# Adapter, conditioned attention, feed-forward, rotation and a mixture of eight experts

A Trainium2 kernel in raw Bass, and a series of changes to it. Each change is traced through the code, then its result is given.

The kernel takes 2048 tokens in four chunks of 512 through a per-domain adapter, conditioned normalisation, biased attention, a feed-forward layer, a rotation and a gate. A last loop then runs eight experts over all kept tokens. A setup phase builds the conditioning vectors, and `cond_ready` releases the chunk loops on the gpsimd, scalar and tensor engines. Every engine has its own instruction stream, and semaphores wrapped in `Count` order them: `of(c, n)` is the threshold for step `n` of chunk `c`, and `free` marks a semaphore that starts one higher and gets one opening increment. Eight PSUM banks are shared by all stages, the gpsimd engine copies each chunk's `h3` into `h3_all` for the experts, and `acc` collects the output that the sync engine stores.

## The inputs

The reference program's inputs, by name, type and shape:

~~~text
x: float32 [32, 64, 256]
itok_B_0_15: int32 [32]
itok_B_34_63: int32 [32]
fside_Bx16xSxS_0: float32 [32, 16, 64, 64]
condB_theta: float32 [32]
condB_phi: float32 [32]
itok_B_6_14: int32 [32]
mask_Bx1xSxS_bk0: bool [32, 1, 64, 64]
L0_cond_down_W: float32 [64, 256]
L0_cond_down_b: float32 [64]
L0_cond_up_W: float32 [256, 64]
L0_cond_up_b: float32 [256]
L0_cond_expert_W: float32 [16, 64, 64]
L0_cond_expert_b: float32 [16, 64]
L0_cond_domain_emb: float32 [16, 64]
L0_cond_ln_gamma: float32 [256]
L0_cond_ln_beta: float32 [256]
L1_cond_W_ada: float32 [256, 512]
L1_cond_b_ada: float32 [512]
L1_cond_Wq: float32 [256, 256]
L1_cond_bq: float32 [256]
L1_cond_Wk: float32 [256, 256]
L1_cond_bk: float32 [256]
L1_cond_Wv: float32 [256, 256]
L1_cond_bv: float32 [256]
L1_cond_Wo: float32 [256, 256]
L1_cond_bo: float32 [256]
L1_cond_W1: float32 [256, 1024]
L1_cond_b1: float32 [1024]
L1_cond_W2: float32 [1024, 256]
L1_cond_b2: float32 [256]
L1_cond_g2: float32 [256]
L1_cond_beta2: float32 [256]
L3_cond_ln_g: float32 [256]
L3_cond_ln_b: float32 [256]
L3_cond_subj_emb: float32 [32, 64]
L3_cond_hyp_w1: float32 [64, 128]
L3_cond_hyp_b1: float32 [128]
L3_cond_hyp_w2: float32 [128, 128]
L3_cond_hyp_b2: float32 [128]
L3_cond_sty_w1: float32 [128, 64]
L3_cond_sty_b1: float32 [64]
L3_cond_sty_w2: float32 [64, 512]
L3_cond_sty_b2: float32 [512]
L3_cond_router_w: float32 [256, 8]
L3_cond_exp_w1: float32 [8, 256, 1024]
L3_cond_exp_b1: float32 [8, 1024]
L3_cond_exp_w2: float32 [8, 1024, 256]
L3_cond_exp_b2: float32 [8, 256]
~~~

## The kernel

This version passes the check below. Parts that the changes do not touch are left out, as marked.

~~~python
from contextlib import ExitStack
import numpy as np
import concourse.bass as bass
import concourse.mybir as mybir
F32 = mybir.dt.float32
I32 = mybir.dt.int32
U8 = mybir.dt.uint8
ALU = mybir.AluOpType
ACT = mybir.ActivationFunctionType
AX = mybir.AxisListType
P = 128
B, S, D = 32, 64, 256
N = B * S
A = 64
NDOM = 16
H, HD = 16, 16
FF = 1024
E = 8
NSUB, SE, SH = 32, 64, 128
CT = 512
NCH = N // CT
CB = CT // S
TT = CT // P
NT = N // P
KD = D // P
KF = FF // P
HALF_PI = float(np.pi / 2)
INV_2PI = float(1.0 / (2 * np.pi))
ROUND = 12582912.0
TWO_PI_PARTS = (6.28125, 0.0019350051879882812, 3.0199159819460083e-07)
MASKED = -1.0e30
RSQRT_SEED = 1597463007.0
class Count:
    def __init__(self, sem, per, start):
        self.sem, self.per, self.start = sem, per, start
    def of(self, c, n):
        return c * self.per + n + self.start
def build(nc, t, out):
    with ExitStack() as ctx:
        def sb(name, shape, dt=F32):
            return ctx.enter_context(nc.sbuf_tensor(name, shape, dt))
        def sem(name):
            return ctx.enter_context(nc.semaphore(name))
        def count(name, per):
            return Count(sem(name), per, 0)
        def free(name, per):
            return Count(sem(name), per, 1)
        bank = [ctx.enter_context(nc.psum_tensor(f"bank{i}", [P, 512], F32)) for i in range(8)]
        ident = sb("ident", [P, P])
        iota_p = sb("iota_p", [P, 1])
        iota_e = sb("iota_e", [P, E])
        parity = sb("parity", [P, 2])
        freqs = sb("freqs", [P, 1])
        down_w = sb("down_w", [P, KD, A])
        down_b = sb("down_b", [A, 1])
        up_w = sb("up_w", [A + 1, D])
# ... lines 57 to 190 left out
        setup_pe, setup_act = sem("setup_pe"), sem("setup_act")
        zeroed = sem("zeroed")
        dom_ready, w_in = sem("dom_ready"), sem("w_in")
        cond_ready = sem("cond_ready")
        mask_ready = sem("mask_ready")
        x_f_in, x_t_in = count("x_f_in", 16), count("x_t_in", 16)
        bias_in = [count(f"bias_in{u}", 16) for u in range(2)]
        w_sel_ready = count("w_sel_ready", 1)
        w_step = count("w_step", 2)
        down_done, hid_ready = free("down_done", 1), count("hid_ready", 1)
        expert_done, hid2_ready = free("expert_done", 1), count("hid2_ready", 1)
        up_done, y_ready = count("up_done", 2), free("y_ready", 2)
        xn1_ready, turn1_done = count("xn1_ready", 1), count("turn1_done", 2)
        ada_scaled, x1_ready = count("ada_scaled", 2), count("x1_ready", 2)
        q_done, q_ready = count("q_done", 2), count("q_ready", 2)
        k_done, k0_ready, k1_ready = count("k_done", 2), count("k0_ready", 1), count("k1_ready", 1)
        v_done, v0_ready, v1_ready = count("v_done", 2), count("v0_ready", 2), count("v1_ready", 2)
        bias_masked = [count(f"bias_masked{u}", 4) for u in range(2)]
        score_done = [count(f"score_done{u}", 4) for u in range(2)]
        biased = [free(f"biased{u}", 4) for u in range(2)]
        max_ready = [count(f"max_ready{u}", 1) for u in range(2)]
        shifted = [count(f"shifted{u}", 1) for u in range(2)]
        exp_ready = [count(f"exp_ready{u}", 1) for u in range(2)]
        inv_ready = [count(f"inv_ready{u}", 1) for u in range(2)]
        prob_ready = [count(f"prob_ready{u}", 1) for u in range(2)]
        prob_turned = [count(f"prob_turned{u}", 4) for u in range(2)]
        p_f_ready = [count(f"p_f_ready{u}", 4) for u in range(2)]
        ctx_done = [count(f"ctx_done{u}", 1) for u in range(2)]
        ctx_ready = [count(f"ctx_ready{u}", 2) for u in range(2)]
        wo_done, x2_ready = free("wo_done", 2), count("x2_ready", 2)
        x2b_ready = count("x2b_ready", 1)
        xn2_ready, turn2_done, h_ready = count("xn2_ready", 1), count("turn2_done", 2), count("h_ready", 2)
        ff1_done, ff_ready = count("ff1_done", KF), free("ff_ready", KF)
        ff2_done, x3_ready = count("ff2_done", 2), free("x3_ready", 2)
        rot_step, odd_ready = count("rot_step", 2), count("odd_ready", 1)
        xn3_ready, turn3_done, h0_ready = count("xn3_ready", 1), count("turn3_done", 2), free("h0_ready", 2)
        h3_ready, h3_kept = count("h3_ready", 1), free("h3_kept", 1)
        logit_done, gap_ready, gap_exp = count("logit_done", 1), count("gap_ready", 1), count("gap_exp", 1)
        gate_ready, gate_turned, gate_f_ready = count("gate_ready", 1), count("gate_turned", 1), count("gate_f_ready", 1)
        b2_done, acc_ready = count("b2_done", 2), free("acc_ready", 2)
        VEC_STEPS = 91
        vec_step = count("vec_step", VEC_STEPS)
        moe_in = [sem(f"moe_in{j}") for j in range(2)]
        m1_done, mh_ready = count("m1_done", 2 * NCH * KF), free("mh_ready", 2 * NCH * KF)
        m2_done, m_acc = free("m2_done", 2 * NCH * 2), free("m_acc", 2 * NCH * 2)
        out_done = sem("out_done")
        early = [
            (ident, t["ident"]), (iota_p, t["iota_p"]), (down_w, t["down_w"].rearrange("(k p) a -> p k a", p=P)),
            (down_b, t["down_b"]), (up_w, t["up_w"]), (dom_emb, t["dom_emb"]), (exp_b, t["exp_b"]),
            (gamma0, t["gamma0"].broadcast_to([P, D])), (beta0, t["beta0"].broadcast_to([P, D])),
            (dom_i, t["dom_i"].broadcast_to([P, B])),
        ]
        cond = [
            (freqs, t["freqs"]), (time_i, t["time_i"].broadcast_to([P, B])), (sub_i, t["sub_i"].broadcast_to([P, B])),
# ... lines 245 to 259 left out
        N_EARLY, N_COND, N_MAIN = 16 * len(early), 16 * len(cond), 16 * len(main)
        block = ctx.enter_context(nc.Block())
        @block.sync
        def _(sp):
            for dst, src in early:
                sp.dma_start(dst[:], src).then_inc(early_in, 16)
            for dst, src in cond:
                sp.dma_start(dst[:], src).then_inc(cond_in, 16)
            sp.wait_ge(dom_ready, 1)
            with sp.Fori(0, B) as b:
                e = sp.value_load(dom_at[0:1, bass.ds(b, 1)], min_val=0, max_val=NDOM - 1)
                sp.dma_start(w_all[:, bass.ds(b, 1), :], t["exp_w"][bass.ds(e, 1), :, :]
                             .rearrange("e a o -> a e o")).then_inc(w_in, 16)
            with sp.Fori(0, NCH) as c:
                sp.wait_ge(down_done.sem, down_done.of(c, 0))
                sp.dma_start(x_f[:], t["x_f"].rearrange("(k p) n -> p k n", p=P)[:, :, bass.ds(c * CT, CT)]
                             ).then_inc(x_f_in.sem, 16)
                sp.wait_ge(y_ready.sem, y_ready.of(c, 0))
                sp.dma_start(x_t[:], t["x_t"].rearrange("(n p) d -> p n d", p=P)[:, bass.ds(c * TT, TT), :]
                             ).then_inc(x_t_in.sem, 16)
                for u in range(2):
                    sp.wait_ge(biased[u].sem, biased[u].of(c, 0))
                    sp.dma_start(bias[u][:].rearrange("p r a h k -> p (r a h k)"),
                                 t["bias"][bass.ds(c * 2 + u, 1), :, :].rearrange("s p n -> (s p) n")
                                 ).then_inc(bias_in[u].sem, 16)
            with sp.Fori(0, E // 2) as i:
                for j in range(2):
                    sp.wait_ge(m2_done.sem, m2_done.of(i, 0))
                    sp.wait_ge(ctx_done[1].sem, ctx_done[1].of(NCH, 0))
                    sp.wait_ge(biased[j].sem, biased[j].of(NCH, 0))
                    sp.dma_start(moe_w1[j][:], t["moe_w1"][bass.ds(i * 2 + j, 1), :, :]
                                 .rearrange("e (k p) f -> p (e k) f", p=P)).then_inc(moe_in[j], 16)
                    sp.dma_start(moe_w2[j][:], t["moe_w2"][bass.ds(i * 2 + j, 1), :, :]
                                 .rearrange("e (k p) d -> p (e k) d", p=P)).then_inc(moe_in[j], 16)
            sp.wait_ge(m_acc.sem, m_acc.of(E // 2, 0))
            sp.dma_start(out.rearrange("(n p) d -> p n d", p=P), acc[:]).then_inc(out_done, 16)
            sp.wait_ge(out_done, 16)
        @block.gpsimd
        def _(pool):
            for free_at_first in (h3_kept,):
                pool.sem_inc(free_at_first.sem, 1)
            for dst, src in main:
                pool.dma_start(dst[:], src).then_inc(main_in, 16)
            pool.wait_ge(cond_in, N_COND)
            pool.tensor_scalar(mask_add[:], mask_u8[:], MASKED, None, ALU.mult).then_inc(mask_ready, 1)
            pool.wait_ge(w_in, 16 * B)
            pool.wait_ge(mask_ready, 1)
            pool.wait_ge(setup, SETUP_DOM)
            pool.wait_ge(cond_ready, 1)
            pool.wait_ge(main_in, N_MAIN)
            with pool.Fori(0, NCH) as c:
                pool.wait_ge(expert_done.sem, expert_done.of(c, 0))
                pool.tensor_tensor(w_sel[:], w_all[:, bass.ds(c * CB, CB), :],
                                   valid[0:A, bass.ds(c * CB, CB)].unsqueeze(2).broadcast_to([A, CB, A]),
                                   ALU.mult).then_inc(w_step.sem, 1)
                pool.tensor_tensor(w_id[:], ident[0:A, 0:A].unsqueeze(1).broadcast_to([A, CB, A]),
                                   invalid[0:A, bass.ds(c * CB, CB)].unsqueeze(2).broadcast_to([A, CB, A]),
                                   ALU.mult).then_inc(w_step.sem, 1)
                pool.wait_ge(w_step.sem, w_step.of(c, 2))
# ... lines 319 to 326 left out
                for k in range(KD):
                    pool.wait_ge(ada_scaled.sem, ada_scaled.of(c, k + 1))
                    if k == 0:
                        pool.wait_ge(wo_done.sem, wo_done.of(c, 0))
                    pool.tensor_tensor(
                        x1[:, k, :].rearrange("p (b s) -> p b s", s=S),
# ... lines 333 to 340 left out
                for u in range(2):
                    pool.wait_ge(inv_ready[u].sem, inv_ready[u].of(c, 1))
                    v = sc[u][:].rearrange("p r a h k -> p (r a h) k")
                    pool.tensor_tensor(v, v, sc_inv[u][:].unsqueeze(2).broadcast_to([P, 32, S]),
                                       ALU.mult).then_inc(prob_ready[u].sem, 1)
                pool.wait_ge(x2_ready.sem, x2_ready.of(c, 2))
                pool.wait_ge(x3_ready.sem, x3_ready.of(c, 0))
                pool.tensor_tensor(x2b[:], x2[:], b2[:].unsqueeze(1).broadcast_to([P, TT, D]),
                                   ALU.add).then_inc(x2b_ready.sem, 1)
                pool.wait_ge(x3_ready.sem, x3_ready.of(c, 2))
                pool.wait_ge(acc_ready.sem, acc_ready.of(c, 0))
                v3 = x3[:].rearrange("p n (i a e) -> p n i a e", a=2, e=2)
                v4 = x4[:].rearrange("p n (i a e) -> p n i a e", a=2, e=2)
# ... lines 354 to 356 left out
                sn = sn.unsqueeze(2).broadcast_to([P, TT, S, 2])
                pool.tensor_tensor(rot[2][:], v3[:, :, :, :, 1], cs, ALU.mult).then_inc(rot_step.sem, 1)
                pool.tensor_tensor(rot[3][:], v3[:, :, :, :, 0], sn, ALU.mult).then_inc(rot_step.sem, 1)
                pool.wait_ge(rot_step.sem, rot_step.of(c, 2))
                pool.tensor_tensor(v4[:, :, :, :, 1], rot[2][:], rot[3][:], ALU.subtract).then_inc(odd_ready.sem, 1)
                pool.wait_ge(h3_ready.sem, h3_ready.of(c, 1))
                pool.tensor_copy(h3_all[:, :, bass.ds(c * CT, CT)], h3[:]).then_inc(h3_kept.sem, 1)
        @block.scalar
        def _(act):
            for free_at_first in (h0_ready, ff_ready, mh_ready):
                act.sem_inc(free_at_first.sem, 1)
            act.wait_ge(setup, SETUP_ANGLES)
            act.activation(sin_t[:], angle[:], ACT.Sin).then_inc(setup_act, 1)
            act.activation(cos_t[:], cos_in[:], ACT.Sin).then_inc(setup_act, 1)
            act.wait_ge(setup_act, 2)
            act.activation(emb[:, 0, :], sin_t[:, 0:B], ACT.Silu).then_inc(setup_act, 1)
            act.activation(emb[:, 1, :], cos_t[:, 0:B], ACT.Silu).then_inc(setup_act, 1)
            act.wait_ge(setup, SETUP_ABS)
            act.activation(soft[:, 1], soft[:, 0], ACT.Exp).then_inc(setup_act, 1)
            act.wait_ge(setup, SETUP_ABS + 1)
            act.activation(soft[:, 3], soft[:, 2], ACT.Ln).then_inc(setup_act, 1)
            act.wait_ge(main_in, N_MAIN)
            act.wait_ge(cond_ready, 1)
            with act.Fori(0, NCH) as c:
                act.wait_ge(down_done.sem, down_done.of(c, 1))
                act.activation(hid[:], bank[4][0:A, :], ACT.Gelu, bias=down_b[:, 0:1]).then_inc(hid_ready.sem, 1)
                for m in range(KD):
                    act.wait_ge(q_done.sem, q_done.of(c, m + 1))
# ... lines 385 to 411 left out
                for f in range(KF):
                    act.wait_ge(ff1_done.sem, ff1_done.of(c, f + 1))
                    act.activation(ff[:, f, :], bank[f % 4][:], ACT.Gelu_apprx_sigmoid,
                                   bias=b1[:, f:f + 1]).then_inc(ff_ready.sem, 1)
                for k in range(KD):
                    act.wait_ge(turn3_done.sem, turn3_done.of(c, k + 1))
                    act.activation(h0[:, k, :], bank[4 + k][:], ACT.Identity, bias=ln_b[:, k:k + 1],
                                   scale=ln_g[:, k:k + 1]).then_inc(h0_ready.sem, 1)
                act.wait_ge(gap_ready.sem, gap_ready.of(c, 1))
                act.activation(gap_e[:], gap[:], ACT.Exp).then_inc(gap_exp.sem, 1)
            with act.Fori(0, E // 2) as i:
                for j in range(2):
                    for n in range(NCH):
                        for f in range(KF):
                            at = (j * NCH + n) * KF + f + 1
                            act.wait_ge(m1_done.sem, m1_done.of(i, at))
                            act.nop(nofuse=True)
                            act.activation(moe_h[:, f, :], bank[f % 4][:], ACT.Relu,
                                           bias=moe_b1[:, bass.ds(i * 2 + j, 1), f]).then_inc(mh_ready.sem, 1)
        @block.vector
        def _(dve):
            for free_at_first in (y_ready, x3_ready, acc_ready, m_acc, biased[0], biased[1]):
                dve.sem_inc(free_at_first.sem, 1)
            done = [0]
            def step(ins):
                done[0] += 1
                ins.then_inc(setup, 1)
                dve.wait_ge(setup, done[0])
            dve.memset(v_bd[:], 0.0).then_inc(zeroed, 1)
            dve.memset(hid2[A:A + 1, :], 1.0).then_inc(zeroed, 1)
            dve.wait_ge(early_in, N_EARLY)
            step(dve.tensor_copy(dom_f[:], dom_i[:]))
            step(dve.tensor_scalar(dom_c[:], dom_f[:], 0.0, float(NDOM - 1), ALU.max, ALU.min))
            dve.tensor_copy(dom_at[:], dom_c[0:1, :]).then_inc(dom_ready, 1)
            step(dve.tensor_tensor(valid[:], dom_f[:], dom_c[:], ALU.is_equal))
            step(dve.tensor_scalar(hot_dom[:], dom_c[0:NDOM, :], iota_p[0:NDOM, 0:1], None, ALU.is_equal))
# ... lines 448 to 495 left out
            step(dve.tensor_tensor(gamma3[:], soft[:, 1], gamma3[:], ALU.subtract))
            step(dve.scalar_tensor_tensor(gamma3[:], sty[:, 0:KD, :], 0.0, gamma3[:], ALU.max, ALU.add))
            dve.wait_ge(setup_act, 6)
            step(dve.tensor_tensor(gamma3[:], gamma3[:], soft[:, 3], ALU.add))
            step(dve.tensor_scalar(gamma3[:], gamma3[:], 1e-8, None, ALU.add))
            dve.wait_ge(setup_pe, 7)
            for m in range(2 * KD):
                step(dve.tensor_scalar(ada[:, m, :], bank[6][:, B * m:B * m + B], b_ada[:, m:m + 1],
                                       1.0 if m < KD else 0.0, ALU.add, ALU.add))
            dve.drain().then_inc(cond_ready, 1)
            dve.wait_ge(main_in, N_MAIN)
            dve.wait_ge(setup_act, 6)
            dve.wait_ge(zeroed, 2)
            with dve.Fori(0, NCH) as c:
                n = [0]
                def vec(ins):
                    n[0] += 1
                    ins.then_inc(vec_step.sem, 1)
                    dve.wait_ge(vec_step.sem, vec_step.of(c, n[0]))
                def rsqrt(w, eps):
                    v, r, a, b = var[:, 0:w], rstd[:, 0:w], newton[:, 0:w], newton2[:, 0:w]
                    vec(dve.tensor_scalar(v, mv[:, 0:w, 1], eps, None, ALU.add))
                    vec(dve.tensor_scalar(r.bitcast(I32), v.bitcast(I32), -0.5, RSQRT_SEED, ALU.mult, ALU.add))
                    for _ in range(3):
                        vec(dve.scalar_tensor_tensor(a, r, -0.5, r, ALU.mult, ALU.mult))
                        vec(dve.tensor_tensor(b, a, v, ALU.mult))
                        vec(dve.scalar_tensor_tensor(r, b, 1.5, r, ALU.add, ALU.mult))
                def token_stats(z):
                    for i in range(TT):
                        ins = dve.bn_stats(stats[:, i, :], z[:, i, :])
                    vec(ins)
                    dve.nop(nofuse=True)
                    for i in range(TT):
                        ins = dve.bn_aggr(mv[:, i, :], stats[:, i, :])
                    vec(ins)
                    rsqrt(TT, 1e-5)
                def normalise(dst, z):
                    for i in range(TT):
                        ins = dve.tensor_scalar(dst[:, i, :], z[:, i, :], mv[:, i, 0:1], rstd[:, i:i + 1],
                                                ALU.subtract, ALU.mult)
                    return ins
                dve.wait_ge(expert_done.sem, expert_done.of(c, 1))
                dve.tensor_tensor(hid2[0:A, :].rearrange("p (b s) -> p b s", s=S),
                                  bank[5][0:A, :].rearrange("p (b s) -> p b s", s=S),
                                  add_o[:, bass.ds(c * CB, CB)].unsqueeze(2).broadcast_to([A, CB, S]),
                                  ALU.add).then_inc(hid2_ready.sem, 1)
                dve.wait_ge(x_t_in.sem, x_t_in.of(c, 16))
                for g in range(2):
                    dve.wait_ge(up_done.sem, up_done.of(c, g + 1))
                    dve.tensor_tensor(y[:, 2 * g:2 * g + 2, :], bank[6 + g][:].rearrange("p (n d) -> p n d", d=D),
                                      x_t[:, 2 * g:2 * g + 2, :], ALU.add).then_inc(y_ready.sem, 1)
                dve.wait_ge(y_ready.sem, y_ready.of(c, 2))
                token_stats(y)
                for i in range(TT):
# ... lines 550 to 587 left out
                for g in range(2):
                    dve.wait_ge(wo_done.sem, wo_done.of(c, g + 1))
                    dve.tensor_tensor(x2[:, 2 * g:2 * g + 2, :], bank[6 + g][:].rearrange("p (n d) -> p n d", d=D),
                                      bo[:].unsqueeze(1).broadcast_to([P, 2, D]), ALU.add).then_inc(x2_ready.sem, 1)
                dve.wait_ge(x2_ready.sem, x2_ready.of(c, 2))
                token_stats(x2)
                normalise(xn2, x2).then_inc(xn2_ready.sem, 1)
                for g in range(2):
                    dve.wait_ge(ff2_done.sem, ff2_done.of(c, g + 1))
                    dve.wait_ge(x2b_ready.sem, x2b_ready.of(c, 1))
                    dve.tensor_tensor(x3[:, 2 * g:2 * g + 2, :], bank[6 + g][:].rearrange("p (n d) -> p n d", d=D),
                                      x2b[:, 2 * g:2 * g + 2, :], ALU.add).then_inc(x3_ready.sem, 1)
                v3 = x3[:].rearrange("p n (i a e) -> p n i a e", a=2, e=2)
                v4 = x4[:].rearrange("p n (i a e) -> p n i a e", a=2, e=2)
# ... lines 602 to 604 left out
                sn = sn.unsqueeze(2).broadcast_to([P, TT, S, 2])
                dve.wait_ge(x3_ready.sem, x3_ready.of(c, 2))
                dve.tensor_tensor(rot[0][:], v3[:, :, :, :, 0], cs, ALU.mult)
                vec(dve.tensor_tensor(rot[1][:], v3[:, :, :, :, 1], sn, ALU.mult))
                vec(dve.tensor_tensor(v4[:, :, :, :, 0], rot[0][:], rot[1][:], ALU.add))
                dve.wait_ge(odd_ready.sem, odd_ready.of(c, 1))
                token_stats(x4)
                normalise(xn3, x4).then_inc(xn3_ready.sem, 1)
                dve.wait_ge(h0_ready.sem, h0_ready.of(c, 2))
                for k in range(KD):
                    for b in range(CB):
                        ins = dve.bn_stats(stats[:, k * CB + b, :], h0[:, k, S * b:S * b + S])
                vec(ins)
                dve.nop(nofuse=True)
                for i in range(KD * CB):
                    ins = dve.bn_aggr(mv[:, i, :], stats[:, i, :])
                vec(ins)
                rsqrt(KD * CB, 1e-8)
                vec(dve.tensor_tensor(in_a[:].rearrange("p (k b) -> p k b", k=KD),
                                      rstd[:].rearrange("p (k b) -> p k b", k=KD),
                                      gamma3[:, :, bass.ds(c * CB, CB)], ALU.mult))
                vec(dve.tensor_tensor(in_b[:], in_a[:], mv[:, :, 0], ALU.mult))
                vec(dve.tensor_tensor(in_b[:].rearrange("p (k b) -> p k b", k=KD),
                                      sty[:, KD:2 * KD, bass.ds(c * CB, CB)],
                                      in_b[:].rearrange("p (k b) -> p k b", k=KD), ALU.subtract))
                dve.wait_ge(h3_kept.sem, h3_kept.of(c, 0))
                for k in range(KD):
                    for b in range(CB):
                        i = k * CB + b
                        ins = dve.tensor_scalar(h3[:, k, S * b:S * b + S], h0[:, k, S * b:S * b + S],
                                                in_a[:, i:i + 1], in_b[:, i:i + 1], ALU.mult, ALU.add)
                ins.then_inc(h3_ready.sem, 1)
                ie = iota_e[:].unsqueeze(1).broadcast_to([P, TT, E])
                def wide(x):
                    return x[:].unsqueeze(2).broadcast_to([P, TT, E])
                def largest(top, hot, values):
                    vec(dve.tensor_reduce(top[:], values[:], AX.X, ALU.max))
                    vec(dve.tensor_tensor(cand[:], values[:], wide(top), ALU.is_equal))
                    vec(dve.scalar_tensor_tensor(cand[:], cand[:], -100.0, ie, ALU.mult, ALU.add))
                    vec(dve.tensor_reduce(first[:], cand[:], AX.X, ALU.min))
                    vec(dve.tensor_tensor(hot[:], cand[:], wide(first), ALU.is_equal))
# ... lines 646 to 661 left out
                for g in range(2):
                    dve.wait_ge(b2_done.sem, b2_done.of(c, g + 1))
                    dve.tensor_tensor(acc[:, bass.ds(c * TT + 2 * g, 2), :],
                                      bank[6 + g][:].rearrange("p (n d) -> p n d", d=D),
                                      x4[:, 2 * g:2 * g + 2, :], ALU.add).then_inc(acc_ready.sem, 1)
                assert n[0] == VEC_STEPS, n[0]
            dve.wait_ge(acc_ready.sem, acc_ready.of(NCH, 0))
            with dve.Fori(0, E // 2) as i:
                for j in range(2):
                    for n4 in range(NCH):
                        for g in range(2):
                            at = (j * NCH + n4) * 2 + g + 1
                            dve.wait_ge(m2_done.sem, m2_done.of(i, at))
                            for h in range(2):
                                tile = n4 * TT + 2 * g + h
                                ins = dve.scalar_tensor_tensor(
                                    acc[:, tile, :], bank[4 + g][:, 256 * h:256 * h + 256],
                                    gate_all[:, tile, bass.ds(i * 2 + j, 1)], acc[:, tile, :], ALU.mult, ALU.add)
                            ins.then_inc(m_acc.sem, 1)
        @block.tensor
        def _(pe):
            for free_at_first in (down_done, expert_done, wo_done, m2_done):
                pe.sem_inc(free_at_first.sem, 1)
            pe.wait_ge(early_in, N_EARLY)
            pe.wait_ge(setup, SETUP_DOM)
            pe.matmul(bank[0][0:A, 0:B], dom_emb[:], hot_dom[:], start=True, stop=False)
            pe.matmul(bank[0][0:A, 0:B], exp_b[:], hot_val[:], start=False, stop=True).then_inc(setup_pe, 1)
            pe.wait_ge(cond_in, N_COND)
            pe.wait_ge(setup, SETUP_SUB)
            pe.matmul(bank[1][0:SE, 0:B], subj_emb[:], hot_sub[:], start=True, stop=True).then_inc(setup_pe, 1)
            pe.wait_ge(setup, SETUP_SE)
            pe.matmul(bank[2][0:SH, 0:B], hyp_w1[:], se[:], start=True, stop=True).then_inc(setup_pe, 1)
            pe.wait_ge(setup, SETUP_SE + 1)
            pe.matmul(bank[3][0:SH, 0:B], hyp_w2[:], hyp1[:], start=True, stop=True).then_inc(setup_pe, 1)
            pe.wait_ge(setup, SETUP_SE + 2)
            pe.matmul(bank[4][0:SH // 2, 0:B], sty_w1[:], hyp2[:], start=True, stop=True).then_inc(setup_pe, 1)
            pe.wait_ge(setup, SETUP_SE + 3)
            for m in range(2 * KD):
                mm = pe.matmul(bank[5][:, B * m:B * m + B], sty_w2[:, P * m:P * m + P], sty1[:], start=True, stop=True)
# ... lines 701 to 706 left out
            mm.then_inc(setup_pe, 1)
            pe.wait_ge(main_in, N_MAIN)
            pe.wait_ge(cond_ready, 1)
            pe.wait_ge(zeroed, 2)
            with pe.Fori(0, NCH) as c:
                def turn(z, k, done):
                    for i in range(TT):
                        mm = pe.transpose(bank[4 + k][:, P * i:P * i + P], z[:, i, P * k:P * k + P], ident[:])
                    mm.then_inc(done.sem, 1)
                pe.wait_ge(x_f_in.sem, x_f_in.of(c, 16))
                pe.wait_ge(h0_ready.sem, h0_ready.of(c, 0))
                for k in range(KD):
                    mm = pe.matmul(bank[4][0:A, :], down_w[:, k, :], x_f[:, k, :], start=(k == 0), stop=(k == KD - 1))
                mm.then_inc(down_done.sem, 1)
                pe.wait_ge(hid_ready.sem, hid_ready.of(c, 1))
                pe.wait_ge(w_sel_ready.sem, w_sel_ready.of(c, 1))
                pe.nop(nofuse=True)
                for b in range(CB):
                    mm = pe.matmul(bank[5][0:A, S * b:S * b + S], w_sel[:, b, :], hid[:, S * b:S * b + S],
                                   start=True, stop=True)
                mm.then_inc(expert_done.sem, 1)
                pe.wait_ge(hid2_ready.sem, hid2_ready.of(c, 1))
                pe.wait_ge(acc_ready.sem, acc_ready.of(c, 0))
                for i in range(TT):
                    mm = pe.matmul(bank[6 + i // 2][:, D * (i % 2):D * (i % 2) + D], hid2[:, P * i:P * i + P], up_w[:],
                                   start=True, stop=True)
                    if i % 2:
                        mm.then_inc(up_done.sem, 1)
                pe.wait_ge(xn1_ready.sem, xn1_ready.of(c, 1))
                for k in range(KD):
                    turn(xn1, k, turn1_done)
                pe.wait_ge(x1_ready.sem, x1_ready.of(c, 2))
                pe.wait_ge(ff_ready.sem, ff_ready.of(c, 0))
                for base, w, done in ((0, wq, q_done), (2, wk, k_done)):
                    for m in range(KD):
# ... lines 742 to 744 left out
                        mm.then_inc(done.sem, 1)
                pe.wait_ge(y_ready.sem, y_ready.of(c, 2))
                for b in range(CB):
                    for s in range(2):
# ... lines 749 to 858 left out
            with pe.Fori(0, E // 2) as i:
                for j in range(2):
                    pe.wait_ge(moe_in[j], i * 32 + 32)
                    for n4 in range(NCH):
# ... lines 863 to 872 left out
                        for g in range(2):
# ... lines 874 to 878 left out
                            for h in range(2):
                                for f in range(KF):
                                    if g == 0 and h == 0:
                                        pe.wait_ge(mh_ready.sem, mh_ready.of(i, (j * NCH + n4) * KF + f + 1))
                                    tok = P * (2 * g + h)
                                    mm = pe.matmul(bank[4 + g][:, D * h:D * h + D], moe_h[:, f, tok:tok + P],
                                                   moe_w2[j][:, f, :], start=(f == 0), stop=(f == KF - 1))
                            mm.then_inc(m2_done.sem, 1)
SETUP_DOM = 6
SETUP_ANGLES = SETUP_DOM + 18
SETUP_SUB = SETUP_ANGLES + 3
SETUP_SE = SETUP_SUB + 4
SETUP_ABS = SETUP_SE + 8
def kernel(**inputs):
    import concourse.bacc as bacc
    from concourse.bass_utils import run_bass_kernel_spmd as run
    a = {k: np.ascontiguousarray(v) for k, v in inputs.items()}
    c_ = np.ascontiguousarray
    def cols(v):
        return c_(v.reshape(-1, P).T)
    def row(v):
        return v.reshape(1, -1)
    x = a["x"].reshape(N, D)
    bias = a["fside_Bx16xSxS_0"].reshape(B // 4, 2, 2, 2, 4, 2, S, S)
    bias = bias.transpose(0, 2, 6, 4, 1, 3, 5, 7).reshape(B // 4, P, 2048)
    mask = a["mask_Bx1xSxS_bk0"].reshape(NT, 2, S, S).transpose(1, 2, 0, 3).reshape(P, NT, S)
    wv = a["L1_cond_Wv"].reshape(D, H // 2, 2, HD).transpose(0, 2, 1, 3).reshape(D, D)
    th = np.stack([a["condB_theta"], a["condB_phi"]], -1).reshape(NT, 2, 2).transpose(1, 0, 2).reshape(2, 1, 2 * NT)
    angles = np.concatenate([np.zeros((P, B), np.float32), np.broadcast_to(th, (2, S, 2 * NT)).reshape(P, 2 * NT)], 1)
    half = D // 2
    freqs = np.exp(np.arange(half, dtype=np.float32) * np.float32(-np.log(10000.0) / (half - 1)))
    lane = np.arange(P)
    laid = {
        "x_f": x.T, "x_t": x, "bias": bias, "mask": mask, "angles": angles,
        "ident": np.eye(P, dtype=np.float32), "iota_p": lane.astype(np.float32).reshape(P, 1),
# ... lines 914 to 936 left out
    for name, v in laid.items():
        arrays[f"in_{name}"] = c_(v)
        tensors[name] = nc.dram_tensor(f"in_{name}", v.shape, mybir.dt.from_np(v.dtype), kind="ExternalInput").ap()
    out = nc.dram_tensor("out_x", (N, D), F32, kind="ExternalOutput").ap()
# ... lines 941 to 944 left out
~~~

## The check

Each version is built for the chip and then run in the instruction-level simulator with its race detector on. The run must end, and the outputs must be finite and agree with the reference within bounds. A version can fail by a data race (a PSUM bank conflict among them), a semaphore race, a deadlock, NaN or inf, wrong values, a read of memory that it has not written, or a refusal by the build. The simulator fills memory that was never written with NaN and refuses most reads of bytes that still belong to an earlier tile.

## Change 1, to the kernel above

~~~diff
--- before.py
+++ after.py
@@ -31,10 +31,10 @@
 MASKED = -1.0e30
 RSQRT_SEED = 1597463007.0
 class Count:
-    def __init__(self, sem, per, start):
-        self.sem, self.per, self.start = sem, per, start
+    def __init__(self, sem, per):
+        self.sem, self.per = sem, per
     def of(self, c, n):
-        return c * self.per + n + self.start
+        return c * self.per + n
 def build(nc, t, out):
     with ExitStack() as ctx:
         def sb(name, shape, dt=F32):
@@ -42,9 +42,7 @@
         def sem(name):
             return ctx.enter_context(nc.semaphore(name))
         def count(name, per):
-            return Count(sem(name), per, 0)
-        def free(name, per):
-            return Count(sem(name), per, 1)
+            return Count(sem(name), per)
         bank = [ctx.enter_context(nc.psum_tensor(f"bank{i}", [P, 512], F32)) for i in range(8)]
         ident = sb("ident", [P, P])
         iota_p = sb("iota_p", [P, 1])
@@ -197,9 +195,9 @@
         bias_in = [count(f"bias_in{u}", 16) for u in range(2)]
         w_sel_ready = count("w_sel_ready", 1)
         w_step = count("w_step", 2)
-        down_done, hid_ready = free("down_done", 1), count("hid_ready", 1)
-        expert_done, hid2_ready = free("expert_done", 1), count("hid2_ready", 1)
-        up_done, y_ready = count("up_done", 2), free("y_ready", 2)
+        down_done, hid_ready = count("down_done", 1), count("hid_ready", 1)
+        expert_done, hid2_ready = count("expert_done", 1), count("hid2_ready", 1)
+        up_done, y_ready = count("up_done", 2), count("y_ready", 2)
         xn1_ready, turn1_done = count("xn1_ready", 1), count("turn1_done", 2)
         ada_scaled, x1_ready = count("ada_scaled", 2), count("x1_ready", 2)
         q_done, q_ready = count("q_done", 2), count("q_ready", 2)
@@ -207,7 +205,7 @@
         v_done, v0_ready, v1_ready = count("v_done", 2), count("v0_ready", 2), count("v1_ready", 2)
         bias_masked = [count(f"bias_masked{u}", 4) for u in range(2)]
         score_done = [count(f"score_done{u}", 4) for u in range(2)]
-        biased = [free(f"biased{u}", 4) for u in range(2)]
+        biased = [count(f"biased{u}", 4) for u in range(2)]
         max_ready = [count(f"max_ready{u}", 1) for u in range(2)]
         shifted = [count(f"shifted{u}", 1) for u in range(2)]
         exp_ready = [count(f"exp_ready{u}", 1) for u in range(2)]
@@ -217,22 +215,22 @@
         p_f_ready = [count(f"p_f_ready{u}", 4) for u in range(2)]
         ctx_done = [count(f"ctx_done{u}", 1) for u in range(2)]
         ctx_ready = [count(f"ctx_ready{u}", 2) for u in range(2)]
-        wo_done, x2_ready = free("wo_done", 2), count("x2_ready", 2)
+        wo_done, x2_ready = count("wo_done", 2), count("x2_ready", 2)
         x2b_ready = count("x2b_ready", 1)
         xn2_ready, turn2_done, h_ready = count("xn2_ready", 1), count("turn2_done", 2), count("h_ready", 2)
-        ff1_done, ff_ready = count("ff1_done", KF), free("ff_ready", KF)
-        ff2_done, x3_ready = count("ff2_done", 2), free("x3_ready", 2)
+        ff1_done, ff_ready = count("ff1_done", KF), count("ff_ready", KF)
+        ff2_done, x3_ready = count("ff2_done", 2), count("x3_ready", 2)
         rot_step, odd_ready = count("rot_step", 2), count("odd_ready", 1)
-        xn3_ready, turn3_done, h0_ready = count("xn3_ready", 1), count("turn3_done", 2), free("h0_ready", 2)
-        h3_ready, h3_kept = count("h3_ready", 1), free("h3_kept", 1)
+        xn3_ready, turn3_done, h0_ready = count("xn3_ready", 1), count("turn3_done", 2), count("h0_ready", 2)
+        h3_ready, h3_kept = count("h3_ready", 1), count("h3_kept", 1)
         logit_done, gap_ready, gap_exp = count("logit_done", 1), count("gap_ready", 1), count("gap_exp", 1)
         gate_ready, gate_turned, gate_f_ready = count("gate_ready", 1), count("gate_turned", 1), count("gate_f_ready", 1)
-        b2_done, acc_ready = count("b2_done", 2), free("acc_ready", 2)
+        b2_done, acc_ready = count("b2_done", 2), count("acc_ready", 2)
         VEC_STEPS = 91
         vec_step = count("vec_step", VEC_STEPS)
         moe_in = [sem(f"moe_in{j}") for j in range(2)]
-        m1_done, mh_ready = count("m1_done", 2 * NCH * KF), free("mh_ready", 2 * NCH * KF)
-        m2_done, m_acc = free("m2_done", 2 * NCH * 2), free("m_acc", 2 * NCH * 2)
+        m1_done, mh_ready = count("m1_done", 2 * NCH * KF), count("mh_ready", 2 * NCH * KF)
+        m2_done, m_acc = count("m2_done", 2 * NCH * 2), count("m_acc", 2 * NCH * 2)
         out_done = sem("out_done")
         early = [
             (ident, t["ident"]), (iota_p, t["iota_p"]), (down_w, t["down_w"].rearrange("(k p) a -> p k a", p=P)),
@@ -363,8 +361,6 @@
                 pool.tensor_copy(h3_all[:, :, bass.ds(c * CT, CT)], h3[:]).then_inc(h3_kept.sem, 1)
         @block.scalar
         def _(act):
-            for free_at_first in (h0_ready, ff_ready, mh_ready):
-                act.sem_inc(free_at_first.sem, 1)
             act.wait_ge(setup, SETUP_ANGLES)
             act.activation(sin_t[:], angle[:], ACT.Sin).then_inc(setup_act, 1)
             act.activation(cos_t[:], cos_in[:], ACT.Sin).then_inc(setup_act, 1)
@@ -430,8 +426,6 @@
                                            bias=moe_b1[:, bass.ds(i * 2 + j, 1), f]).then_inc(mh_ready.sem, 1)
         @block.vector
         def _(dve):
-            for free_at_first in (y_ready, x3_ready, acc_ready, m_acc, biased[0], biased[1]):
-                dve.sem_inc(free_at_first.sem, 1)
             done = [0]
             def step(ins):
                 done[0] += 1
@@ -680,8 +674,6 @@
                             ins.then_inc(m_acc.sem, 1)
         @block.tensor
         def _(pe):
-            for free_at_first in (down_done, expert_done, wo_done, m2_done):
-                pe.sem_inc(free_at_first.sem, 1)
             pe.wait_ge(early_in, N_EARLY)
             pe.wait_ge(setup, SETUP_DOM)
             pe.matmul(bank[0][0:A, 0:B], dom_emb[:], hot_dom[:], start=True, stop=False)
@@ -901,7 +893,7 @@
     x = a["x"].reshape(N, D)
     bias = a["fside_Bx16xSxS_0"].reshape(B // 4, 2, 2, 2, 4, 2, S, S)
     bias = bias.transpose(0, 2, 6, 4, 1, 3, 5, 7).reshape(B // 4, P, 2048)
-    mask = a["mask_Bx1xSxS_bk0"].reshape(NT, 2, S, S).transpose(1, 2, 0, 3).reshape(P, NT, S)
+    mask = a["mask_Bx1xSxS_bk0"].reshape(NT, 2, S, S).transpose(1, 2, 0, 3).reshape(P, NT, S).view(np.uint8)
     wv = a["L1_cond_Wv"].reshape(D, H // 2, 2, HD).transpose(0, 2, 1, 3).reshape(D, D)
     th = np.stack([a["condB_theta"], a["condB_phi"]], -1).reshape(NT, 2, 2).transpose(1, 0, 2).reshape(2, 1, 2 * NT)
     angles = np.concatenate([np.zeros((P, B), np.float32), np.broadcast_to(th, (2, S, 2 * NT)).reshape(P, 2 * NT)], 1)
~~~

The change drops `Count.start`, `free` and the opening `sem_inc` loops of the scalar, vector and tensor engines, keeps the gpsimd loop on `h3_kept`, and views the mask as uint8. Two things are to be checked: whether `h3_kept.of(c, 0)` is reached only after the earlier chunk's copy out of `h3` has ended, and whether each other formerly `free` semaphore has matching increments and thresholds.

The gpsimd loop `for free_at_first in (h3_kept,):` still adds 1, while `h3_kept.of(c, 0)` is now plainly `c`. After k copies the semaphore stands at k + 1, so the vector wait passes with c - 1 copies ended, one short. `h3` itself stays covered: the vector engine has already passed `odd_ready.of(c, 1)`, and that subtract follows the earlier chunk's copy on gpsimd, whose cores each work in strict FIFO order by the Trainium skill's TensorE page.

The other thirteen semaphores lose start and opening increment together, and the uint8 view keeps the mask's bytes.

The surplus bites where nothing else covers it. Chunk 3's copy into `h3_all` is gpsimd's last instruction, and `h3_kept` is the only semaphore it raises. Four copies end at 5, but the threshold for four copies, `of(NCH, 0)`, is 4, met by three copies and the opening increment. The tensor engine's expert loop can read the last 512 tokens of `h3_all` while that copy writes them, which is a data race.

Verdict: it fails with a data race.

Result: the version failed with a data race.

~~~text
RaceCondition: Single-core race (core 0)
READ(h3_all) without proper synchronization with prior op WRITE(h3_all) which is Pool instruction #110, but this READ is only synchronized with Pool instructions through #109.
Prior Instruction I-319 :  PL TensorCopy out=[dt.float32@h3_all_set:R[Pool_tmp_324][[4096, 128], [2048, 2], [1, 512]]] in=[dt.float32@h3_set:[[1024, 128], [1, 1024]]]  update:S[h3_kept]++1
Current Instruction I-2627 :  PE Matmult wait:S[mh_ready]>=R[PE_tmp_2583] out=[dt.float32@bank0_set:[[512, 128], [1, 512]]] in=[dt.float32@h3_all_set+1536:[[4096, 128], [1, 512]], dt.float32@v_bd_set:[[2048, 128], [1, 128]]] start_tensor_calc=True stop_tensor_calc=False tile_size=(128, 128) tile_position=(0, 0) 
~~~

## Change 2, to the kernel above

~~~diff
--- before.py
+++ after.py
@@ -31,10 +31,10 @@
 MASKED = -1.0e30
 RSQRT_SEED = 1597463007.0
 class Count:
-    def __init__(self, sem, per, start):
-        self.sem, self.per, self.start = sem, per, start
+    def __init__(self, sem, per):
+        self.sem, self.per = sem, per
     def of(self, c, n):
-        return c * self.per + n + self.start
+        return c * self.per + n
 def build(nc, t, out):
     with ExitStack() as ctx:
         def sb(name, shape, dt=F32):
@@ -42,9 +42,7 @@
         def sem(name):
             return ctx.enter_context(nc.semaphore(name))
         def count(name, per):
-            return Count(sem(name), per, 0)
-        def free(name, per):
-            return Count(sem(name), per, 1)
+            return Count(sem(name), per)
         bank = [ctx.enter_context(nc.psum_tensor(f"bank{i}", [P, 512], F32)) for i in range(8)]
         ident = sb("ident", [P, P])
         iota_p = sb("iota_p", [P, 1])
@@ -197,9 +195,9 @@
         bias_in = [count(f"bias_in{u}", 16) for u in range(2)]
         w_sel_ready = count("w_sel_ready", 1)
         w_step = count("w_step", 2)
-        down_done, hid_ready = free("down_done", 1), count("hid_ready", 1)
-        expert_done, hid2_ready = free("expert_done", 1), count("hid2_ready", 1)
-        up_done, y_ready = count("up_done", 2), free("y_ready", 2)
+        down_done, hid_ready = count("down_done", 1), count("hid_ready", 1)
+        expert_done, hid2_ready = count("expert_done", 1), count("hid2_ready", 1)
+        up_done, y_ready = count("up_done", 2), count("y_ready", 2)
         xn1_ready, turn1_done = count("xn1_ready", 1), count("turn1_done", 2)
         ada_scaled, x1_ready = count("ada_scaled", 2), count("x1_ready", 2)
         q_done, q_ready = count("q_done", 2), count("q_ready", 2)
@@ -207,7 +205,7 @@
         v_done, v0_ready, v1_ready = count("v_done", 2), count("v0_ready", 2), count("v1_ready", 2)
         bias_masked = [count(f"bias_masked{u}", 4) for u in range(2)]
         score_done = [count(f"score_done{u}", 4) for u in range(2)]
-        biased = [free(f"biased{u}", 4) for u in range(2)]
+        biased = [count(f"biased{u}", 4) for u in range(2)]
         max_ready = [count(f"max_ready{u}", 1) for u in range(2)]
         shifted = [count(f"shifted{u}", 1) for u in range(2)]
         exp_ready = [count(f"exp_ready{u}", 1) for u in range(2)]
@@ -217,22 +215,22 @@
         p_f_ready = [count(f"p_f_ready{u}", 4) for u in range(2)]
         ctx_done = [count(f"ctx_done{u}", 1) for u in range(2)]
         ctx_ready = [count(f"ctx_ready{u}", 2) for u in range(2)]
-        wo_done, x2_ready = free("wo_done", 2), count("x2_ready", 2)
+        wo_done, x2_ready = count("wo_done", 2), count("x2_ready", 2)
         x2b_ready = count("x2b_ready", 1)
         xn2_ready, turn2_done, h_ready = count("xn2_ready", 1), count("turn2_done", 2), count("h_ready", 2)
-        ff1_done, ff_ready = count("ff1_done", KF), free("ff_ready", KF)
-        ff2_done, x3_ready = count("ff2_done", 2), free("x3_ready", 2)
+        ff1_done, ff_ready = count("ff1_done", KF), count("ff_ready", KF)
+        ff2_done, x3_ready = count("ff2_done", 2), count("x3_ready", 2)
         rot_step, odd_ready = count("rot_step", 2), count("odd_ready", 1)
-        xn3_ready, turn3_done, h0_ready = count("xn3_ready", 1), count("turn3_done", 2), free("h0_ready", 2)
-        h3_ready, h3_kept = count("h3_ready", 1), free("h3_kept", 1)
+        xn3_ready, turn3_done, h0_ready = count("xn3_ready", 1), count("turn3_done", 2), count("h0_ready", 2)
+        h3_ready, h3_kept = count("h3_ready", 1), count("h3_kept", 1)
         logit_done, gap_ready, gap_exp = count("logit_done", 1), count("gap_ready", 1), count("gap_exp", 1)
         gate_ready, gate_turned, gate_f_ready = count("gate_ready", 1), count("gate_turned", 1), count("gate_f_ready", 1)
-        b2_done, acc_ready = count("b2_done", 2), free("acc_ready", 2)
+        b2_done, acc_ready = count("b2_done", 2), count("acc_ready", 2)
         VEC_STEPS = 91
         vec_step = count("vec_step", VEC_STEPS)
         moe_in = [sem(f"moe_in{j}") for j in range(2)]
-        m1_done, mh_ready = count("m1_done", 2 * NCH * KF), free("mh_ready", 2 * NCH * KF)
-        m2_done, m_acc = free("m2_done", 2 * NCH * 2), free("m_acc", 2 * NCH * 2)
+        m1_done, mh_ready = count("m1_done", 2 * NCH * KF), count("mh_ready", 2 * NCH * KF)
+        m2_done, m_acc = count("m2_done", 2 * NCH * 2), count("m_acc", 2 * NCH * 2)
         out_done = sem("out_done")
         early = [
             (ident, t["ident"]), (iota_p, t["iota_p"]), (down_w, t["down_w"].rearrange("(k p) a -> p k a", p=P)),
@@ -296,8 +294,6 @@
             sp.wait_ge(out_done, 16)
         @block.gpsimd
         def _(pool):
-            for free_at_first in (h3_kept,):
-                pool.sem_inc(free_at_first.sem, 1)
             for dst, src in main:
                 pool.dma_start(dst[:], src).then_inc(main_in, 16)
             pool.wait_ge(cond_in, N_COND)
@@ -363,8 +359,6 @@
                 pool.tensor_copy(h3_all[:, :, bass.ds(c * CT, CT)], h3[:]).then_inc(h3_kept.sem, 1)
         @block.scalar
         def _(act):
-            for free_at_first in (h0_ready, ff_ready, mh_ready):
-                act.sem_inc(free_at_first.sem, 1)
             act.wait_ge(setup, SETUP_ANGLES)
             act.activation(sin_t[:], angle[:], ACT.Sin).then_inc(setup_act, 1)
             act.activation(cos_t[:], cos_in[:], ACT.Sin).then_inc(setup_act, 1)
@@ -430,8 +424,6 @@
                                            bias=moe_b1[:, bass.ds(i * 2 + j, 1), f]).then_inc(mh_ready.sem, 1)
         @block.vector
         def _(dve):
-            for free_at_first in (y_ready, x3_ready, acc_ready, m_acc, biased[0], biased[1]):
-                dve.sem_inc(free_at_first.sem, 1)
             done = [0]
             def step(ins):
                 done[0] += 1
@@ -680,8 +672,6 @@
                             ins.then_inc(m_acc.sem, 1)
         @block.tensor
         def _(pe):
-            for free_at_first in (down_done, expert_done, wo_done, m2_done):
-                pe.sem_inc(free_at_first.sem, 1)
             pe.wait_ge(early_in, N_EARLY)
             pe.wait_ge(setup, SETUP_DOM)
             pe.matmul(bank[0][0:A, 0:B], dom_emb[:], hot_dom[:], start=True, stop=False)
~~~

The change removes `Count.start` and `free`, makes every such semaphore a plain `count`, and deletes the opening `sem_inc` loops on the gpsimd, scalar, vector and tensor engines. Two things are to be checked: whether each formerly `free` semaphore loses exactly one increment along with its start of 1, and whether every first-chunk wait on `of(c, 0)`, now for zero, guards a buffer with no earlier use.

The deleted loops named `h3_kept` on gpsimd; `h0_ready`, `ff_ready` and `mh_ready` on scalar; `y_ready`, `x3_ready`, `acc_ready`, `m_acc` and both `biased` on vector; `down_done`, `expert_done`, `wo_done` and `m2_done` on tensor. These fourteen are exactly the ones that `free` made. Count and threshold both fall by 1, so each wait asks for the same finished instructions. `m_acc.of(E // 2, 0)` asks for 64, and 4 × 2 × 4 × 2 increments supply 64.

At c = 0, `down_done`, `y_ready` and `biased` admit the first loads of `x_f`, `x_t` and `bias`. `expert_done`, `wo_done`, `x3_ready`, `acc_ready` and `h3_kept` admit the first chunk writes of `w_sel`, `x1`, `x2b`, `x4` and `h3`.

The tensor engine's printed zero waits concern banks, most of which the setup used. It stands behind `pe.wait_ge(cond_ready, 1)`, which the vector engine raises by a drain after its last setup read of `bank[6]`. The expert weight loads also wait for `ctx_done[1].of(NCH, 0)` and `biased[j].of(NCH, 0)`, that is 4 and 16.

Verdict: it passes the check.

Result: the version passed the check.

## Change 3, on top of change 2

~~~diff
--- before.py
+++ after.py
@@ -31,10 +31,10 @@
 MASKED = -1.0e30
 RSQRT_SEED = 1597463007.0
 class Count:
-    def __init__(self, sem, per):
-        self.sem, self.per = sem, per
+    def __init__(self, sem, per, start):
+        self.sem, self.per, self.start = sem, per, start
     def of(self, c, n):
-        return c * self.per + n
+        return c * self.per + n + self.start
 def build(nc, t, out):
     with ExitStack() as ctx:
         def sb(name, shape, dt=F32):
@@ -42,7 +42,9 @@
         def sem(name):
             return ctx.enter_context(nc.semaphore(name))
         def count(name, per):
-            return Count(sem(name), per)
+            return Count(sem(name), per, 0)
+        def free(name, per):
+            return Count(sem(name), per, 1)
         bank = [ctx.enter_context(nc.psum_tensor(f"bank{i}", [P, 512], F32)) for i in range(8)]
         ident = sb("ident", [P, P])
         iota_p = sb("iota_p", [P, 1])
@@ -229,8 +231,8 @@
         VEC_STEPS = 91
         vec_step = count("vec_step", VEC_STEPS)
         moe_in = [sem(f"moe_in{j}") for j in range(2)]
-        m1_done, mh_ready = count("m1_done", 2 * NCH * KF), count("mh_ready", 2 * NCH * KF)
-        m2_done, m_acc = count("m2_done", 2 * NCH * 2), count("m_acc", 2 * NCH * 2)
+        m1_done, mh_ready = count("m1_done", 2 * NCH * KF), free("mh_ready", 2 * NCH * KF)
+        m2_done, m_acc = free("m2_done", 2 * NCH * 2), free("m_acc", 2 * NCH * 2)
         out_done = sem("out_done")
         early = [
             (ident, t["ident"]), (iota_p, t["iota_p"]), (down_w, t["down_w"].rearrange("(k p) a -> p k a", p=P)),
@@ -294,15 +296,15 @@
             sp.wait_ge(out_done, 16)
         @block.gpsimd
         def _(pool):
+            for free_at_first in (h3_kept,):
+                pool.sem_inc(free_at_first.sem, 1)
             for dst, src in main:
                 pool.dma_start(dst[:], src).then_inc(main_in, 16)
             pool.wait_ge(cond_in, N_COND)
             pool.tensor_scalar(mask_add[:], mask_u8[:], MASKED, None, ALU.mult).then_inc(mask_ready, 1)
             pool.wait_ge(w_in, 16 * B)
             pool.wait_ge(mask_ready, 1)
-            pool.wait_ge(setup, SETUP_DOM)
-            pool.wait_ge(cond_ready, 1)
-            pool.wait_ge(main_in, N_MAIN)
+            pool.wait_ge(dom_ready, 1)
             with pool.Fori(0, NCH) as c:
                 pool.wait_ge(expert_done.sem, expert_done.of(c, 0))
                 pool.tensor_tensor(w_sel[:], w_all[:, bass.ds(c * CB, CB), :],
@@ -672,6 +674,8 @@
                             ins.then_inc(m_acc.sem, 1)
         @block.tensor
         def _(pe):
+            for free_at_first in (down_done, expert_done, wo_done, m2_done):
+                pe.sem_inc(free_at_first.sem, 1)
             pe.wait_ge(early_in, N_EARLY)
             pe.wait_ge(setup, SETUP_DOM)
             pe.matmul(bank[0][0:A, 0:B], dom_emb[:], hot_dom[:], start=True, stop=False)
~~~

The change brings back `free` for `mh_ready`, `m2_done` and `m_acc`, the opening `sem_inc` loops on gpsimd and tensor, and replaces three gpsimd waits by one on `dom_ready`. Two things are to be checked: whether each semaphore's start matches the opening increment it receives, and whether `dom_ready` guarantees that `valid` and all else the gpsimd loop reads is written.

`h3_kept`, `down_done`, `expert_done` and `wo_done` each receive an opening increment but remain `count`, with start 0. `expert_done` thus stands at 1 before any expert matmul, and `expert_done.of(0, 1)` is 1. The vector engine, which raises `cond_ready` itself, passes this wait and reads `bank[5][0:A, :]`. The setup wrote only four blocks of `B` = 32 columns there, 128 of 512, and the expert matmuls stand behind `hid_ready`. The read meets columns that nobody has written.

The scalar read of `bank[4]` behind `down_done.of(0, 1)` is early too, but the scalar engine must first switch its table from Ln to Gelu, and `bank[5]` cannot fill until that activation ends.

`dom_ready` rises with the copy into `dom_at`, and the step writing `valid` is issued after it, so the `w_sel` product is unordered against it. Those bytes come one short vector step later, while the product waits for 32 loads; only the order is missing. `mh_ready` and `m_acc` lack their opening increment, so waits on them ask for one too many, the sync engine's final one for 65 of 64, but the printed ones all come after the chunk loops.

Verdict: it reads memory that it has not written, or goes out of bounds.

Result: the version read memory that it had not written, or went out of bounds.

~~~text
RuntimeError: Attempt to read data for psum tensor bank5 (id: 6) accessed memory that's partially uninitialized
~~~

## Change 4, on top of change 2

~~~diff
--- before.py
+++ after.py
@@ -494,7 +494,7 @@
             for m in range(2 * KD):
                 step(dve.tensor_scalar(ada[:, m, :], bank[6][:, B * m:B * m + B], b_ada[:, m:m + 1],
                                        1.0 if m < KD else 0.0, ALU.add, ALU.add))
-            dve.drain().then_inc(cond_ready, 1)
+            dve.nop().then_inc(cond_ready, 1)
             dve.wait_ge(main_in, N_MAIN)
             dve.wait_ge(setup_act, 6)
             dve.wait_ge(zeroed, 2)
@@ -516,7 +516,6 @@
                     for i in range(TT):
                         ins = dve.bn_stats(stats[:, i, :], z[:, i, :])
                     vec(ins)
-                    dve.nop(nofuse=True)
                     for i in range(TT):
                         ins = dve.bn_aggr(mv[:, i, :], stats[:, i, :])
                     vec(ins)
@@ -891,7 +890,7 @@
     x = a["x"].reshape(N, D)
     bias = a["fside_Bx16xSxS_0"].reshape(B // 4, 2, 2, 2, 4, 2, S, S)
     bias = bias.transpose(0, 2, 6, 4, 1, 3, 5, 7).reshape(B // 4, P, 2048)
-    mask = a["mask_Bx1xSxS_bk0"].reshape(NT, 2, S, S).transpose(1, 2, 0, 3).reshape(P, NT, S)
+    mask = a["mask_Bx1xSxS_bk0"].reshape(NT, 2, S, S).transpose(1, 2, 0, 3).reshape(P, NT, S).view(np.uint8)
     wv = a["L1_cond_Wv"].reshape(D, H // 2, 2, HD).transpose(0, 2, 1, 3).reshape(D, D)
     th = np.stack([a["condB_theta"], a["condB_phi"]], -1).reshape(NT, 2, 2).transpose(1, 0, 2).reshape(2, 1, 2 * NT)
     angles = np.concatenate([np.zeros((P, B), np.float32), np.broadcast_to(th, (2, S, 2 * NT)).reshape(P, 2 * NT)], 1)
~~~

The change raises `cond_ready` from a vector `nop` instead of a `drain`, removes the `nop` between `bn_stats` and `bn_aggr` in `token_stats`, and views the mask as uint8. Two things are to be checked: whether every vector write that waiters on `cond_ready` rely on has landed when it rises, and whether every `bn_aggr` in `token_stats` is ordered after the `bn_stats` writing its `stats` row.

Apart from two memsets and the copy into `dom_at`, each setup write in the printed vector code goes through `step`, which attaches an increment of `setup` to the instruction and then waits for `setup` to reach `done[0]`. The four `ada` steps are the last of them. A `nop` is handled by the sequencer and does not itself wait for the datapath, as the Trainium skill's PSUM page states, but here it stands behind the wait for the last step's own completion increment. Since every step adds one, that count means that all have ended. The two memsets are carried by `zeroed`, and `dom_at` by `dom_ready`.

In `token_stats` the four `bn_stats` write rows 0 to 3 of `stats`. `vec(ins)` puts an increment of `vec_step` on the fourth and waits for it before the first `bn_aggr` is reached. Rows 0 to 2 lie further back in the vector engine's FIFO queue, so the same wait covers them. The deleted `nop` carried no semaphore and was not counted in `VEC_STEPS`, which stays at 91. The uint8 view leaves the mask's bytes alone.

Verdict: it passes the check.

Result: the version passed the check.

## Change 5, on top of change 2

~~~diff
--- before.py
+++ after.py
@@ -607,7 +607,6 @@
                     for b in range(CB):
                         ins = dve.bn_stats(stats[:, k * CB + b, :], h0[:, k, S * b:S * b + S])
                 vec(ins)
-                dve.nop(nofuse=True)
                 for i in range(KD * CB):
                     ins = dve.bn_aggr(mv[:, i, :], stats[:, i, :])
                 vec(ins)
@@ -710,7 +709,6 @@
                 mm.then_inc(down_done.sem, 1)
                 pe.wait_ge(hid_ready.sem, hid_ready.of(c, 1))
                 pe.wait_ge(w_sel_ready.sem, w_sel_ready.of(c, 1))
-                pe.nop(nofuse=True)
                 for b in range(CB):
                     mm = pe.matmul(bank[5][0:A, S * b:S * b + S], w_sel[:, b, :], hid[:, S * b:S * b + S],
                                    start=True, stop=True)
@@ -891,7 +889,7 @@
     x = a["x"].reshape(N, D)
     bias = a["fside_Bx16xSxS_0"].reshape(B // 4, 2, 2, 2, 4, 2, S, S)
     bias = bias.transpose(0, 2, 6, 4, 1, 3, 5, 7).reshape(B // 4, P, 2048)
-    mask = a["mask_Bx1xSxS_bk0"].reshape(NT, 2, S, S).transpose(1, 2, 0, 3).reshape(P, NT, S)
+    mask = a["mask_Bx1xSxS_bk0"].reshape(NT, 2, S, S).transpose(1, 2, 0, 3).reshape(P, NT, S).view(np.uint8)
     wv = a["L1_cond_Wv"].reshape(D, H // 2, 2, HD).transpose(0, 2, 1, 3).reshape(D, D)
     th = np.stack([a["condB_theta"], a["condB_phi"]], -1).reshape(NT, 2, 2).transpose(1, 0, 2).reshape(2, 1, 2 * NT)
     angles = np.concatenate([np.zeros((P, B), np.float32), np.broadcast_to(th, (2, S, 2 * NT)).reshape(P, 2 * NT)], 1)
~~~

The change removes the vector `nop` between `bn_stats` and `bn_aggr` over `h0` and the tensor `nop` before the expert matmuls, and views the mask as uint8. Two things are to be checked: whether every expert matmul reads `w_sel` and `hid` only after `w_sel_ready` and `hid_ready` are reached, and whether every `bn_aggr` is ordered after the `bn_stats` writing its `stats` row.

The eight expert matmuls read `w_sel[:, b, :]` and `hid`. In front of them still stand `pe.wait_ge(hid_ready.sem, hid_ready.of(c, 1))` and `pe.wait_ge(w_sel_ready.sem, w_sel_ready.of(c, 1))`. The `nop` behind these waits carried no semaphore and touched no buffer. Matmuls start in program order. The tensor queue may pull a weight load ahead of matmuls in flight, and the matmuls of the down projection have ended by then: `hid_ready` rises from an activation that waited for `down_done.of(c, 1)`.

Over `h0`, 2 × 8 = 16 `bn_stats` write rows 0 to 15 of `stats`. `vec(ins)` gives the sixteenth an increment of `vec_step` and holds the vector stream until it arrives, so row 15 is complete before the first `bn_aggr`. Rows 0 to 14 were issued earlier in the same FIFO queue, so the same wait covers them. The removed `nop` added nothing to `n[0]`, so the assertion on 91 steps holds and every later `vec_step.of(c, n)` keeps its value. The mask view changes the dtype and no byte.

Verdict: it passes the check.

Result: the version passed the check.
